# A change to a kernel

A Trainium2 kernel in raw Bass. Each change is traced through the code before it is run; then its result is given, and at the end why.

## The inputs

From the reference program:

~~~python
kernel_name = 'mk_metaformer_d4_conv_nchw384_r4_38385e'
~~~

The reference program's inputs, by name, type and shape:

~~~text
x: float32 [16, 96, 16, 16]
L0_conv_w_large: float32 [96, 1, 13, 13]
L0_conv_w_small: float32 [96, 1, 3, 3]
L0_conv_g_l: float32 [96]
L0_conv_b_l: float32 [96]
L0_conv_m_l: float32 [96]
L0_conv_v_l: float32 [96]
L0_conv_g_s: float32 [96]
L0_conv_b_s: float32 [96]
L0_conv_m_s: float32 [96]
L0_conv_v_s: float32 [96]
L0_conv_g_i: float32 [96]
L0_conv_b_i: float32 [96]
L0_conv_m_i: float32 [96]
L0_conv_v_i: float32 [96]
L0_ffn_gate_w: float32 [96, 4]
L0_ffn_gate_b: float32 [4]
L0_ffn_w1: float32 [4, 96, 384]
L0_ffn_b1: float32 [4, 384]
L0_ffn_w2: float32 [4, 384, 96]
L0_ffn_b2: float32 [4, 96]
L1_conv_Wq: float32 [96, 24]
L1_conv_q_scale: float32 [96]
L1_conv_q_bias: float32 [96]
L1_conv_Wk: float32 [96, 96]
L1_conv_k_scale: float32 [96]
L1_conv_k_bias: float32 [96]
L1_conv_Wv: float32 [192, 96]
L1_conv_v_scale: float32 [192]
L1_conv_v_bias: float32 [192]
L1_conv_Wp: float32 [24, 192]
L1_conv_p_scale: float32 [24]
L1_conv_p_bias: float32 [24]
L1_conv_Wo: float32 [96, 24]
L1_conv_o_scale: float32 [96]
L1_conv_o_bias: float32 [96]
L1_ffn_gate_w: float32 [96, 4]
L1_ffn_gate_b: float32 [4]
L1_ffn_w1: float32 [4, 96, 384]
L1_ffn_b1: float32 [4, 384]
L1_ffn_w2: float32 [4, 384, 96]
L1_ffn_b2: float32 [4, 96]
L2_conv_w_v: float32 [96, 1, 3, 3]
L2_conv_b_v: float32 [96]
L2_conv_w_q: float32 [96, 1, 3, 3]
L2_conv_b_q: float32 [96]
L2_conv_w_k: float32 [96, 1, 3, 3]
L2_conv_b_k: float32 [96]
L2_conv_w_off1: float32 [96, 1, 3, 3]
L2_conv_b_off1: float32 [96]
L2_conv_ln_g: float32 [96]
L2_conv_ln_b: float32 [96]
L2_conv_w_off2: float32 [2, 96]
L2_conv_w_out: float32 [96, 96]
L2_ffn_gate_w: float32 [96, 4]
L2_ffn_gate_b: float32 [4]
L2_ffn_w1: float32 [4, 96, 384]
L2_ffn_b1: float32 [4, 384]
L2_ffn_w2: float32 [4, 384, 96]
L2_ffn_b2: float32 [4, 96]
L3_conv_wq_dw: float32 [96, 1, 3, 3]
L3_conv_wq_bn_g: float32 [96]
L3_conv_wq_bn_b: float32 [96]
L3_conv_wq_bn_m: float32 [96]
L3_conv_wq_bn_v: float32 [96]
L3_conv_wq_pw: float32 [128, 96]
L3_conv_wkv_dw: float32 [96, 1, 3, 3]
L3_conv_wkv_bn_g: float32 [96]
L3_conv_wkv_bn_b: float32 [96]
L3_conv_wkv_bn_m: float32 [96]
L3_conv_wkv_bn_v: float32 [96]
L3_conv_wkv_pw: float32 [256, 96]
L3_conv_wo: float32 [96, 128]
L3_conv_bo: float32 [96]
L3_ffn_W1: float32 [384, 96]
L3_ffn_b1: float32 [384]
L3_ffn_W2: float32 [96, 384]
L3_ffn_b2: float32 [96]
~~~

## The kernel

This version passes the check below. Parts that the changes do not touch are left out, as marked.

~~~python
from contextlib import ExitStack
import numpy as np
import concourse.bass as bass
from concourse import mybir
F32 = mybir.dt.float32
F32R = mybir.dt.float32r
ALU = mybir.AluOpType
ACT = mybir.ActivationFunctionType
AX = mybir.AxisListType
P = 128
C = 96
CB = C + 1
NI = 16
SIDE = 16
PIX = SIDE * SIDE
NT = NI * PIX // P
HALF = C // 2
KL, KS = 13, 3
GC = P // SIDE
NG = C // GC
NE, HID = 4, 4 * C
KC = HID // P
GT = 4
# ... lines 24 to 30 left out
def wait(eng, sem, count):
    if isinstance(count, int) and count <= 0:
        return
    eng.wait_ge(sem, count)
class Chain:
    def __init__(self, eng, sem, start=0):
        self.eng, self.sem, self.start, self.n = eng, sem, start, 0
    def sync(self, ins):
        ins.then_inc(self.sem, 1)
        self.n += 1
        self.eng.wait_ge(self.sem, self.start + self.n)
def layernorm_stats(dve, chain, tiles, stats, mean, var, eps, rows=P):
    n = len(tiles)
    for j, tile in enumerate(tiles):
        last = dve.bn_stats(stats[0:rows, j, :], tile)
    chain.sync(last)
    s = stats[0:rows, 0:n, :]
    dve.tensor_tensor(mean[0:rows, 0:n], s[:, :, 1], s[:, :, 4], ALU.subtract)
    chain.sync(dve.tensor_tensor(var[0:rows, 0:n], s[:, :, 2], s[:, :, 5], ALU.add))
    dve.scalar_tensor_tensor(out=mean[0:rows, 0:n], in0=mean[0:rows, 0:n], scalar=0.25,
                             in1=mean[0:rows, 0:n], op0=ALU.mult, op1=ALU.mult)
    chain.sync(dve.tensor_scalar(var[0:rows, 0:n], var[0:rows, 0:n], 1.0 / C, eps, ALU.mult, ALU.add))
    chain.sync(dve.tensor_tensor(var[0:rows, 0:n], var[0:rows, 0:n], mean[0:rows, 0:n], ALU.add))
def layernorm_apply(dve, chain, tiles, outs, stats, mean, rstd, rows=P):
    n = len(tiles)
    s = stats[0:rows, 0:n, :]
    chain.sync(dve.tensor_tensor(mean[0:rows, 0:n], s[:, :, 1], s[:, :, 4], ALU.add))
    chain.sync(dve.tensor_scalar(mean[0:rows, 0:n], mean[0:rows, 0:n], 0.5, None, ALU.mult))
    for j, (tile, out) in enumerate(zip(tiles, outs)):
        last = dve.tensor_scalar(out, tile, mean[0:rows, j:j + 1], rstd[0:rows, j:j + 1],
                                 ALU.subtract, ALU.mult)
    return last
class Scope:
    def __init__(self, nc, ctx, tag):
        self.nc, self.ctx, self.tag = nc, ctx, tag
    def sb(self, name, shape, dtype=F32):
        return self.ctx.enter_context(self.nc.sbuf_tensor(f"{self.tag}_{name}", shape, dtype))
    def psum(self, name, shape):
        return self.ctx.enter_context(self.nc.psum_tensor(f"{self.tag}_{name}", shape, F32))
    def sem(self, name):
        return self.nc.alloc_semaphore(name=f"{self.tag}_{name}")
# ... lines 72 to 74 left out
def load_weights(sp, T, A):
    def moe_weights(n):
        for t, name in zip(T["moe"][n], ("w1", "w2", "gw", "b2")):
            sp.dma_start(t[tuple(slice(None) for _ in t.shape)], A[f"{name}_{n}"]).then_inc(T["moe_in"][n], 16)
    moe_weights(0)
    for name in LATE:
        t = T[name]
        if name == "l3_wkv":
            sp.dma_start(t[:, 0:2 * INNER], A[name]).then_inc(T["late_in"], 16)
        else:
            sp.dma_start(t[tuple(slice(None) for _ in t.shape)], A[name]).then_inc(T["late_in"], 16)
    moe_weights(1)
    moe_weights(2)
class WeightWork:
    def __init__(self, s, T, bank):
        self.T, self.bank = T, bank
# ... lines 91 to 96 left out
        self.rs_done, self.mu_in, self.centred, self.signs = (
            s.sem(n) for n in ("rs_done", "mu_in", "centred", "signs"))
    def w2_groups(self, k):
        return self.w2[:, k, 0:QG * (C // QG)].rearrange("p (g r) -> p g r", g=QG)
    def dve_sums(self, dve, chain):
        T, rs, mu = self.T, self.rs, self.mu
# ... lines 103 to 112 left out
        dve.tensor_reduce(rs[0:C, 0, :], g1, AX.X, ALU.add)
        for k in range(KC):
            chain.sync(dve.tensor_reduce(mu[:, 0, :], self.w2_groups(k), AX.X, ALU.add))
# ... lines 116 to 142 left out
        dve.tensor_tensor(sg[0:C, 0, :], sg[0:C, 0, :], w1[0:C, :], ALU.subtract)
        chain.sync(dve.tensor_tensor(sg[:, 1, 0:KC * C], sg[:, 1, 0:KC * C], w2f, ALU.subtract))
        dve.tensor_tensor(w1[0:C, :], w1[0:C, :], sg[0:C, 0, :], ALU.add)
        dve.tensor_tensor(w2f, w2f, sg[:, 1, 0:KC * C], ALU.add)
# ... lines 147 to 153 stand in the diff
        band_s = s.sb("band_s", [P, NG, KS, SIDE])
        full = s.sb("full", [P, NG * KL, GC, SIDE])
        bn = s.sb("bn", [P, 4, 3, NG])
        inv = s.sb("inv", [P, 3, NG])
        shift = s.sb("shift", [P, 3, NG])
        eye = s.sb("eye", [P, SIDE])
        eyes = s.sb("eyes", [P, NG, SIDE])
        own = s.sb("own", [P, GC])
        mhalf = s.sb("mhalf", [P, 3 * NG])
        stats = s.sb("stats", [P, NT, 6])
        mean = s.sb("mean", [P, NT])
        var = s.sb("var", [P, NT])
# ... lines 166 to 185 stand in the diff
        @block.sync
        def _(sp):
            for h in range(2):
                half = slice(h * SIDE, (h + 1) * SIDE)
# ... lines 190 to 208 stand in the diff
            pool.wait_ge(mhalf_set, 1)
            pool.wait_ge(v_eps, 1)
            pool.tensor_tensor(inv[:, :, :], shift[:, :, :], mhalf[:, :].rearrange("p (k g) -> p k g", k=3),
                               ALU.pow).then_inc(bn_pow, 1)
            for h in range(2):
                half = slice(h * SIDE, (h + 1) * SIDE)
                pool.wait_ge(ln_var, h + 1)
                pool.tensor_tensor(rstd[:, half], var[:, half], mhalf[:, 0:SIDE], ALU.pow).then_inc(ln_rstd, 1)
        @block.scalar
        def _(act):
            act.dma_start(bn[:, :, :, :], A["bn"]).then_inc(bn_in, 16)
            act.dma_start(band[:, :, :, :], A["band"]).then_inc(w_in, 16)
            act.dma_start(band_s[:, :, :, :], A["band_s"]).then_inc(w_in, 16)
            act.dma_start(eye[:, :], A["eye"]).then_inc(w_in, 16)
            act.dma_start(own[:, :], A["own"]).then_inc(w_in, 16)
            def fill(chunk):
                groups = slice(chunk * FG, (chunk + 1) * FG)
                rows = slice(chunk * FG * KL, (chunk + 1) * FG * KL)
                for k in range(GC):
                    last = act.activation(full[:, rows, k, :], band[:, groups, :, :].rearrange("p g r x -> p (g r) x"),
                                          ACT.Copy, scale=own[:, k:k + 1])
                last.then_inc(full_done, 1)
            act.wait_ge(band_done, 1)
            fill(0)
            for g2 in range(NG // 2):
                act.wait_ge(turned, g2 + 1)
                act.activation(xt[:, 2 * g2:2 * g2 + 2, :, :].rearrange("p g i r -> p (g i r)"), tp[g2 % 2][:, :],
                               ACT.Copy).then_inc(xt_done, 1)
            act.wait_ge(band_done, 2)
            fill(1)
            for g in range(NG):
                act.wait_ge(conv_done, g + 1)
                if g >= 2:
                    act.wait_ge(back_done, g - 1)
                act.activation(conv[:, g % 2, :], cp[g % 2][:, 0:PIX], ACT.Identity,
                               bias=shift[:, 0, g:g + 1]).then_inc(conv_out, 1)
                if g in (1, 3):
                    fill(2 + g // 2)
            work.act_signs(act)
        @block.vector
        def _(dve):
            chain = Chain(dve, dve_step)
            dve.wait_ge(bn_in, 16)
            chain.sync(dve.tensor_scalar(shift[:, :, :], bn[:, 3, :, :], BN_EPS, None, ALU.add))
            dve.sem_inc(v_eps, 1)
            tiles = [x0[:, t, :] for t in range(NT)]
            halves = [slice(h * SIDE, (h + 1) * SIDE) for h in range(2)]
            for h, half in enumerate(halves):
                dve.wait_ge(x0_in[h], 16)
                layernorm_stats(dve, chain, tiles[half], stats[:, half, :], mean[:, half], var[:, half], 1e-6)
# ... lines 259 to 265 left out
            dve.wait_ge(w_in, 64)
            def merge_bands(lo, hi):
                gs, n = slice(lo, hi), hi - lo
# ... lines 269 to 272 left out
                chain.sync(dve.tensor_tensor(eyes[:, gs, :], eye[:, :].unsqueeze(1).broadcast_to([P, n, SIDE]),
# ... lines 274 to 281 left out
            for h, half in enumerate(halves):
                dve.wait_ge(ln_rstd, h + 1)
                layernorm_apply(dve, chain, tiles[half], [xn[:, h, :, t] for t in range(SIDE)],
                                stats[:, half, :], mean[:, half], rstd[:, half]).then_inc(xn_done, 1)
# ... lines 286 to 306 stand in the diff
            pe.wait_ge(ident_in, 16)
            pe.wait_ge(xn_done, 2)
            for g2 in range(NG // 2):
                if g2 >= 2:
                    pe.wait_ge(xt_done, g2 - 1)
                for k in range(4):
                    g, h = 2 * g2 + k // 2, k % 2
                    last = pe.transpose(tp[g2 % 2][:, k * P:(k + 1) * P], xn[:, h, GC * g:GC * (g + 1), :]
                                        .rearrange("p c x -> p (c x)"), ident[:, :])
# ... lines 316 to 329 left out
            def turn_back(g):
                pe.wait_ge(conv_out, g + 1)
                if g >= 2:
                    pe.wait_ge(back_out, g - 1)
                for h in range(2):
                    last = pe.transpose(bp[g % 2][:, h * P:(h + 1) * P], conv[:, g % 2, h * P:(h + 1) * P],
                                        ident[:, :])
                last.then_inc(back_done, 1)
            conv_group(0)
            for g in range(NG):
                if g + 1 < NG:
                    conv_group(g + 1)
                turn_back(g)
                if g == NG - 4:
                    work.pe_means(pe)
def moe(nc, T, A, layer):
    w1, w2, gw, b2 = T["moe"][layer]
    X, ident = T["X"], T["ident"]
    STEPS = NT // GT
    UPS = 4
    with ExitStack() as ctx:
        s = Scope(nc, ctx, f"moe{layer}")
        w1h = s.sb("w1h", [CB, NE * KC, P], F32R)
        w1l = s.sb("w1l", [CB, NE * KC, P], F32R)
        xn = s.sb("xn", [P, GT, C])
# ... lines 355 to 374 left out
        names = ("consts", "var_done", "rstd_done", "logit_done", "exp_done", "dve_step", "xn_done", "turned",
                 "xt_done", "xl_done", "w_high", "w_low", "gates_in", "gates_read", "up_done", "hid_done",
                 "down_done", "added")
        (consts, var_done, rstd_done, logit_done, exp_done, dve_step, xn_done, turned, xt_done, xl_done, w_high,
         w_low, gates_in, gates_read, up_done, hid_done, down_done, added) = (s.sem(n) for n in names)
        block = ctx.enter_context(nc.Block())
        def steps(eng, step):
            step(0, 0, False)
            with eng.Fori(1, STEPS // 2) as i:
                step(2 * i - 1, 1, False)
                step(2 * i, 0, False)
# ... lines 386 to 391 stand in the diff
            pool.memset(euler[:, :], float(np.e)).then_inc(consts, 1)
            pool.wait_ge(consts, 1)
            pool.memset(xt[C:CB, :, :], 1.0).then_inc(consts, 1)
            pool.wait_ge(consts, 2)
            def rstd_of(g):
                pool.wait_ge(var_done, g + 1)
                pool.tensor_tensor(rstd[:, :], var[:, :], mhalf[:, :], ALU.pow).then_inc(rstd_done, 1)
            def exp_of(g):
                pool.wait_ge(logit_done, g + 1)
                pool.tensor_tensor(prob[:, :, :], euler[:, :].rearrange("p (t e) -> p t e", e=NE),
                                   logit[:, :, :], ALU.pow).then_inc(exp_done, 1)
            with pool.Fori(0, STEPS) as g:
                rstd_of(g)
                exp_of(g)
        @block.vector
        def _(dve):
            STATS, APPLY, GATES = 4, 2, 15
            EACH = STATS + APPLY + GATES + 2 * NE
            def stats_of(g, chain):
                layernorm_stats(dve, chain, [X[:, GT * g + j, :] for j in range(GT)], stats, mean, var, 1e-5)
                dve.sem_inc(var_done, 1)
            def apply_of(g, chain):
                wait(dve, rstd_done, g + 1)
                wait(dve, turned, g)
                layernorm_apply(dve, chain, [X[:, GT * g + j, :] for j in range(GT)],
                                [xn[:, j, :] for j in range(GT)], stats, mean, rstd).then_inc(xn_done, 1)
# ... lines 418 to 421 left out
            def gates_of(g, p, chain):
# ... lines 423 to 425 left out
                chain.sync(dve.tensor_reduce(smax[:, :], scores, AX.X, ALU.max))
# ... lines 427 to 432 left out
                chain.sync(dve.tensor_reduce(smax[:, :], prob[:, :, :], AX.X, ALU.add))
# ... lines 434 to 449 left out
                chain.sync(dve.tensor_reduce(smax[:, :], best, AX.X, ALU.add))
# ... lines 451 to 453 left out
            def bias_sums(g, p, chain):
                for e in range(NE):
                    for j in range(GT):
                        x = X[:, GT * g + j, :]
# ... lines 458 to 460 left out
            def expert_sum(g, p, e, chain):
                wait(dve, down_done, NE * g + e + 1)
                for j in range(GT):
                    x = X[:, GT * g + j, :]
# ... lines 465 to 467 left out
                dve.sem_inc(added, 1)
# ... lines 469 to 495 left out
        @block.scalar
        def _(act):
            def gelus(g, e):
                for k in range(KC):
                    n = e * KC + k
                    if k == 0:
                        wait(act, down_done, NE * (g - 1) + e + 1)
                    wait(act, up_done, NE * KC * g + n + 1)
                    act.activation(hid[:, n, :], up[n % UPS][:, :], ACT.Gelu).then_inc(hid_done, 1)
            def turned_out(g, p):
                wait(act, turned, g + 1)
                act.activation(xh[0:C, p, :], tp[0:C, :], ACT.Copy)
                act.activation(xt[0:C, p, :], tp[0:C, :], ACT.Copy).then_inc(xt_done, 1)
            act.wait_ge(T["moe_in"][layer], 64)
            act.wait_ge(consts, 2)
            act.activation(xh[C:CB, :, :], xt[C:CB, :, :], ACT.Copy)
            act.activation(xl[C:CB, :, :], xt[C:CB, :, :], ACT.Copy, scale=0.0)
            act.activation(expert(w1h, 0), expert(w1, 0), ACT.Copy).then_inc(w_high, 1)
            turned_out(0, 0)
            for e in range(1, NE):
                act.activation(expert(w1h, e), expert(w1, e), ACT.Copy).then_inc(w_high, 1)
            gelus(0, 0)
            def step(g, p, last):
                gelus(g, 1)
                gelus(g, 2)
                if not last:
                    turned_out(g + 1, 1 - p)
                gelus(g, 3)
                if not last:
                    gelus(g + 1, 0)
            steps(act, step)
        @block.tensor
        def _(pe):
            def turn(g):
                wait(pe, xn_done, g + 1)
                wait(pe, xt_done, g)
                for j in range(GT):
                    last = pe.transpose(tp[0:C, j * P:(j + 1) * P], xn[:, j, :], ident[:, :])
# ... lines 534 to 551 left out
            def downs(g, e):
                wait(pe, hid_done, NE * KC * g + (e + 1) * KC)
                wait(pe, added, NE * g + e - 1)
# ... lines 555 to 573 left out
            pe.wait_ge(T["moe_in"][layer], 64)
# ... lines 575 to 579 left out
def l1_attention(nc, T, A):
    X, ident = T["X"], T["ident"]
    H, NB = HEADS, NI
# ... lines 583 to 586 left out
    with ExitStack() as ctx:
        s = Scope(nc, ctx, "l1c")
        wqk, wv, wpt, sp_, wo, wx, low, sel = (T[f"l1_{n}"] for n in
                                               ("wqk", "wv", "wpt", "sp", "wo", "wx", "low", "sel"))
# ... lines 591 to 594 left out
        xn = s.sb("xn", [P, 2, 2, P])
# ... lines 596 to 608 left out
        stats = s.sb("stats", [P, NT, 6])
        diff = s.sb("diff", [P, NT])
        mean = s.sb("mean", [P, NT])
        var = s.sb("var", [P, NT])
        rstd = s.sb("rstd", [P, NT])
        mhalf = s.sb("mhalf", [P, NT])
# ... lines 615 to 618 left out
        unit_bank = (m1, m2, m1)
        names = ("consts", "vs_ones", "w_scaled", "w2_in", "w2_done", "sel_done", "w_high", "w_low", "var_done",
                 "rstd_done", "dve_step", "xn_in", "xn_done", "tok_in", "xi_done", "x_high", "xl_done", "x_low",
                 "unit_in", "unit_high", "unit_done", "v_in", "v_done", "scored", "maxed", "spread", "nm_in", "nm_high",
# ... lines 623 to 629 stand in the diff
            g, lo = h // 2, KS3 * (h % 2)
            unit, col = (kind, g * PIX) if g < 2 else (2, kind * PIX)
            return qk[lo:lo + KS3, b % RQ, unit, col:col + PIX]
        @block.gpsimd
        def _(pool):
            pool.memset(mhalf[:, :], -0.5).then_inc(S["consts"], 1)
            pool.memset(vs[:, :, :, :], 1.0).then_inc(S["vs_ones"], 1)
            pool.wait_ge(S["consts"], 1)
            def rstd_of(n, part):
                pool.wait_ge(S["var_done"], n + 1)
                pool.tensor_tensor(rstd[:, part], var[:, part], mhalf[:, part], ALU.pow).then_inc(S["rstd_done"], 1)
            rstd_of(0, slice(0, FIRST))
            def twice(b):
                wait(pool, S["xn_in"], b + 1)
                wait(pool, S["x_low"], b - 1)
                pool.tensor_copy(xn[:, b % 2, :, C:CT], xn[:, b % 2, :, C - DS:C]).then_inc(S["xn_done"], 1)
            def tokens_low(b):
                r = b % RX2
                wait(pool, S["x_high"], b + 1)
                pool.tensor_tensor(xl[:, r, :], xi[:, b % RX, :], xs[:, r, :].bitcast(F32), ALU.subtract
                                   ).then_inc(S["xl_done"], 1)
                wait(pool, S["xl_done"], b + 1)
                pool.tensor_copy(xs[C:CT, r, :], xl[C:CT, r, :].bitcast(F32)).then_inc(S["x_low"], 1)
            for st in range(-4, NB):
                if live(st + 4):
                    twice(st + 4)
                if live(st + 3):
# ... lines 657 to 663 stand in the diff
            def ln_stats(lo, hi):
                for t in range(lo, hi):
                    last = dve.bn_stats(stats[:, t, :], X[:, t, :])
                chain.sync(last)
                part = slice(lo, hi)
                d, m, v, q = diff[:, part], mean[:, part], var[:, part], stats[:, part, :]
                dve.tensor_tensor(d, q[:, :, 1], q[:, :, 4], ALU.subtract)
                dve.tensor_tensor(m, q[:, :, 1], q[:, :, 4], ALU.add)
                chain.sync(dve.tensor_tensor(v, q[:, :, 2], q[:, :, 5], ALU.add))
                dve.scalar_tensor_tensor(out=d, in0=d, scalar=0.25, in1=d, op0=ALU.mult, op1=ALU.mult)
                dve.tensor_scalar(m, m, 0.5, None, ALU.mult)
                chain.sync(dve.tensor_scalar(v, v, 1.0 / C, 1e-6, ALU.mult, ALU.add))
# ... lines 676 to 682 stand in the diff
                    last = dve.tensor_scalar(xn[:, b % 2, t, 0:C], X[:, n, :], mean[:, n:n + 1], rstd[:, n:n + 1],
                                             ALU.subtract, ALU.mult)
                last.then_inc(S["xn_in"], 1)
            def row_max(b, k):
# ... lines 687 to 689 left out
                for i in range(2):
                    last = dve.tensor_reduce(nmax[:, :, 0, 2 * k + i], sc_ps[i][:, :].rearrange("p (t m) -> p t m", t=2),
                                             AX.X, ALU.max, negate=True)
# ... lines 693 to 702 left out
            def unit_low(b, n):
# ... lines 704 to 706 left out
                for c in range(2) if n == 2 else (slice(0, 2),):
                    cols = slice(c * PIX, (c + 1) * PIX) if n == 2 else slice(0, 2 * PIX)
# ... lines 709 to 713 left out
            def norm_heads(b):
# ... lines 715 to 718 left out
                for t in range(2):
                    half = slice(t, 2 * H, 2)
                    last = dve.scalar_tensor_tensor(out=ro[:, t, :].rearrange("p (h d) -> p h d", h=H),
                                                    in0=o[:, half, 0:DH], scalar=0.0,
                                                    in1=rinv[:, half].unsqueeze(2).broadcast_to([P, H, DH]),
                                                    op0=ALU.max, op1=ALU.mult)
                last.then_inc(S["ro_done"], 1)
            def add_out(b):
                wait(dve, S["y_in"], b + 1)
                x = X[:, 2 * b:2 * b + 2, :].rearrange("p t c -> p (t c)")
                dve.scalar_tensor_tensor(out=x, in0=m2[:, 0:2 * C], scalar=0.0, in1=x, op0=ALU.max, op1=ALU.add
                                         ).then_inc(S["added"], 1)
            chain.sync(dve.memset(xn[:, :, :, CT:P], 0.0))
# ... lines 732 to 737 stand in the diff
            ln_apply(0)
            dve.wait_ge(S["w_high"], 1)
            dve.scalar_tensor_tensor(out=wl[:, :, :, :].rearrange("p a g n -> p (a g n)"),
                                     in0=wh[:, :, :, :].rearrange("p a g n -> p (a g n)").bitcast(F32), scalar=-1.0,
# ... lines 742 to 748 left out
            for st in range(-2, NB + 2):
# ... lines 750 to 761 left out
                if live(st + 1):
                    row_max(st + 1, 2)
                    spread(st + 1)
# ... lines 765 to 771 stand in the diff
                    add_out(st - 1)
        @block.scalar
        def _(act):
            def tokens_out(b):
# ... lines 776 to 831 left out
        @block.tensor
        def _(pe):
# ... lines 834 to 839 left out
            def turn_tokens(b):
# ... lines 841 to 843 left out
                for t in range(2):
                    last = pe.transpose(m3[:, t * P:(t + 1) * P], xn[:, b % 2, t, :], ident[:, :])
                last.then_inc(S["tok_in"], 1)
            def unit(b, n):
                if n == 0:
                    wait(pe, S["w_low"], 1)
                    wait(pe, S["x_low"], b + 1)
                    wait(pe, S["unit_done"], 3 * b)
                elif n == 1:
                    wait(pe, S["added"], b - 3)
# ... lines 854 to 879 left out
            def turned_scores(b, k):
# ... lines 881 to 884 left out
                for m in range(2):
                    cols = slice(m * PIX, (m + 1) * PIX)
# ... lines 887 to 890 left out
                    for i in range(2):
                        rows = slice(KS3 * i, KS3 * (i + 1))
                        last = pe.matmul(st_ps[i][:, cols], selr[rows, 2 * k + i, :], nms[rows, :],
# ... lines 894 to 911 left out
            def turn_heads(b):
                wait(pe, S["ro_done"], b + 1)
                wait(pe, S["unit_done"], min(3 * (b + 3) + 2, 3 * NB))
                for a in range(2):
                    for t in range(2):
                        last = pe.transpose(m2[0:C, a * PIX + t * P:a * PIX + (t + 1) * P],
                                            ro[:, t, a * C:(a + 1) * C], ident[:, :])
                last.then_inc(S["ht_in"], 1)
            def turn_maxima(b):
# ... lines 921 to 923 left out
                for t in range(2):
                    last = pe.transpose(m3[:, t * P:(t + 1) * P], nmax[:, t, :, :].rearrange("p r n -> p (r n)"),
                                        ident[:, :])
                last.then_inc(S["nm_in"], 1)
            def mix(b):
                wait(pe, S["ht_done"], b + 1)
                for t in range(2):
                    half = slice(t * P, (t + 1) * P)
                    y = m2[:, t * C:(t + 1) * C]
                    pe.matmul(y, xi[0:CT + 1, b % RX, half], wx[:, :], start=True, stop=False)
                    pe.matmul(y, rt[:, 0, half], w2[:, 0, :], start=False, stop=False)
                    last = pe.matmul(y, rt[:, 1, half], w2[:, 1, :], start=False, stop=True)
# ... lines 936 to 982 left out
def l2_sample(nc, T, A, R):
    X, ident = T["X"], T["ident"]
    Q, K, V = R["Q"], R["K"], R["V"]
    TAPS = KS * KS
    with ExitStack() as ctx:
# ... lines 988 to 990 left out
        xn = s.sb("xn", [P, 2, C])
# ... lines 992 to 1011 left out
        tp, qp, kp, op, fp, gp, vp, sp_ = (s.psum(n, [P, 512]) for n in
                                           ("tp", "qp", "kp", "op", "fp", "gp", "vp", "sp"))
        names = ("consts", "tap_done", "diag_done", "var_done", "rstd_done", "ovar_done", "orstd_done", "dve_step",
# ... lines 1015 to 1017 left out
        S = {n: s.sem(n) for n in names}
        block = ctx.enter_context(nc.Block())
        @block.gpsimd
        def _(pool):
            pool.memset(xp[:, :, :, :], 0.0)
            pool.memset(off[:, :], 0.0)
            pool.memset(on[:, :], 0.0)
            pool.memset(mhalf[:, :], -0.5).then_inc(S["consts"], 1)
            pool.wait_ge(S["consts"], 1)
            pool.memset(diag[C:P, :, :, :], 0.0).then_inc(S["consts"], 1)
            pool.wait_ge(S["consts"], 2)
            def tokens_rstd(b):
                wait(pool, S["var_done"], b + 1)
                pool.tensor_tensor(rstd[:, :], var[:, :], mhalf[:, :], ALU.pow).then_inc(S["rstd_done"], 1)
            def offsets_rstd(b):
                wait(pool, S["ovar_done"], b + 1)
                pool.tensor_tensor(orstd[0:KPIX, :], ovar[0:KPIX, :], mhalf[0:KPIX, 0:1], ALU.pow
                                   ).then_inc(S["orstd_done"], 1)
            tokens_rstd(0)
            with pool.Fori(0, NI - 1) as b:
                offsets_rstd(b)
                tokens_rstd(b + 1)
            offsets_rstd(NI - 1)
# ... lines 1041 to 1050 left out
        @block.vector
        def _(dve):
            def ln_stats(b, chain):
                layernorm_stats(dve, chain, [X[:, 2 * b + t, :] for t in range(2)], stats, mean, var, 1e-6)
                dve.sem_inc(S["var_done"], 1)
            def ln_apply(b, chain):
                wait(dve, S["rstd_done"], b + 1)
                wait(dve, S["turned"], b)
                layernorm_apply(dve, chain, [X[:, 2 * b + t, :] for t in range(2)], [xn[:, t, :] for t in range(2)],
# ... lines 1060 to 1071 left out
            def body(b, p, last):
# ... lines 1073 to 1075 left out
                for t in range(1, TAPS):
# ... lines 1077 to 1081 left out
                    if t == TAPS_A:
# ... lines 1083 to 1088 left out
                        if not last:
                            ln_stats(b + 1, chain)
# ... lines 1091 to 1102 left out
            ln_stats(0, chain)
            ln_apply(0, chain)
            for w in range(3):
                for t in range(TAPS):
                    ins = dve.tensor_scalar(diag[0:C, w, t, :], ident[0:C, 0:C], taps[:, w, t:t + 1], None, ALU.mult)
# ... lines 1108 to 1112 left out
        def _(act):
# ... lines 1114 to 1163 left out
        def _(pe):
# ... lines 1165 to 1191 left out
            def body(b, p, last):
# ... lines 1193 to 1200 left out
                pe.transpose(fp[:, 0:C], off[:, :], ident[0:C, 0:C]).then_inc(S["on_in"], 1)
# ... lines 1202 to 1206 left out
                pe.transpose(fp[0:C, 0:P], on[:, :], ident[:, :]).then_inc(S["og_in"], 1)
# ... lines 1208 to 1220 left out
def l2_mix(nc, T, A, R):
    X, ident = T["X"], T["ident"]
    Q, K, V = R["Q"], R["K"], R["V"]
    with ExitStack() as ctx:
# ... lines 1225 to 1241 left out
        S = {n: s.sem(n) for n in names}
        block = ctx.enter_context(nc.Block())
        PARTS = [(g, j) for g in range(N3) for j in range(4)]
        def rows(t, g, j, n):
            return t[HC2 * j:HC2 * (j + 1), :, g, 0:n]
        def chans(t, g, j, n):
            return t[HC2 * g:HC2 * (g + 1), :, n * j:n * (j + 1)]
        @block.gpsimd
        def _(pool):
            for g, j in PARTS[0:6]:
                ins = pool.tensor_copy(rows(vr, g, j, KP), chans(V, g, j, KP))
            ins.then_inc(S["moved_pool"], 1)
        @block.vector
        def _(dve):
# ... lines 1256 to 1297 left out
        def _(act):
            for g, j in PARTS[5:]:
                ins = act.activation(rows(qr, g, j, QP), chans(Q, g, j, QP), ACT.Copy)
            ins.then_inc(S["moved_act"], 1)
            def scores_out(b, p):
                wait(act, S["at_in"], b + 1)
                wait(act, S["o_in"], b - 1)
                act.activation(at[:, p, :], ap_[p][0:HG * KP, 0:N3 * QP], ACT.Copy).then_inc(S["at_out"], 1)
            def outputs_out(b, p):
                wait(act, S["o_in"], b + 1)
                act.activation(orow[:, b, :, :], op[p][:, 0:N3 * QP].rearrange("p (g m) -> p g m", g=N3), ACT.Copy
                               ).then_inc(S["o_out"], 1)
            scores_out(0, 0)
            for b in range(1, 4):
                scores_out(b, b % 2)
                outputs_out(b - 1, (b - 1) % 2)
            with act.Fori(2, NI // 2) as i:
                scores_out(2 * i, 0)
                outputs_out(2 * i - 1, 1)
                scores_out(2 * i + 1, 1)
                outputs_out(2 * i, 0)
            outputs_out(NI - 1, 1)
            act.wait_ge(S["o_out"], NI)
            for g, j in PARTS[7:]:
                ins = act.activation(chans(oc, g, j, QP), rows(orow, g, j, QP), ACT.Copy)
            ins.then_inc(S["back_act"], 1)
        @block.tensor
        def _(pe):
# ... lines 1326 to 1380 left out
TG = GI * PIX // P
QB, Q_EPS = 128.0, 1e-5
def l3_conv(nc, T, A):
    X, ident = T["X"], T["ident"]
    TAPS = KS * KS
    VW = INNER + INNER + C
    with ExitStack() as ctx:
# ... lines 1388 to 1394 left out
        xn = s.sb("xn", [P, 2, C])
# ... lines 1396 to 1420 left out
        S = {n: s.sem(n) for n in names}
        block = ctx.enter_context(nc.Block())
# ... lines 1423 to 1431 left out
        def _(pool):
            pool.memset(xp[:, :, :, :], 0.0)
            pool.memset(ones[:, :], 1.0)
            pool.memset(mhalf[:, :], -0.5).then_inc(S["consts"], 1)
            pool.wait_ge(S["consts"], 1)
            pool.memset(diag[C:P, :, :], 0.0).then_inc(S["consts"], 1)
            pool.wait_ge(S["consts"], 2)
            pool.wait_ge(S["v_eps"], 1)
            pool.tensor_tensor(inv[:, :], shift[:, :], mhalf[0:C, :], ALU.pow).then_inc(S["bn_pow"], 1)
            with pool.Fori(0, NI) as b:
                pool.wait_ge(S["var_done"], b + 1)
                pool.tensor_tensor(rstd[:, :], var[:, :], mhalf[:, :], ALU.pow).then_inc(S["rstd_done"], 1)
                pool.wait_ge(S["xn_done"], b + 1)
                x = X[:, bass.ds(2 * b, 2), :]
                pool.tensor_tensor(x, x, bo[:, :].unsqueeze(1).broadcast_to([P, 2, C]), ALU.add
                                   ).then_inc(S["bias_done"], 1)
# ... lines 1448 to 1450 left out
        def _(dve):
            def ln_stats(b, chain):
                layernorm_stats(dve, chain, [X[:, 2 * b + t, :] for t in range(2)], stats, mean, var, 1e-6)
                dve.sem_inc(S["var_done"], 1)
            def ln_apply(b, chain):
                wait(dve, S["rstd_done"], b + 1)
# ... lines 1457 to 1530 left out
            dve.scalar_tensor_tensor(out=X[:, :, :].rearrange("p t c -> p (t c)"),
                                     in0=vw[:, :, :].rearrange("p t c -> p (t c)"), scalar=m0[:, 0:1],
                                     in1=X[:, :, :].rearrange("p t c -> p (t c)"), op0=ALU.mult, op1=ALU.add)
        @block.scalar
        def _(act):
# ... lines 1536 to 1579 left out
        @block.tensor
        def _(pe):
            def turn(b):
                wait(pe, S["xn_done"], b + 1)
                wait(pe, S["q_out"], b)
                for t in range(2):
                    ins = pe.transpose(tp[0:C, t * P:(t + 1) * P], xn[:, t, :], ident[:, :])
# ... lines 1587 to 1624 left out
            def turn_z(b):
                wait(pe, S["z_out"], b + 1)
                wait(pe, S["zt_out"], b)
                for t in range(2):
                    ins = pe.transpose(zp[:, t * P:(t + 1) * P], z[:, t, :], ident[:, :])
# ... lines 1630 to 1663 left out
def l3_ffn(nc, T, A, out):
    X, ident = T["X"], T["ident"]
# ... lines 1666 to 1668 left out
    with ExitStack() as ctx:
# ... lines 1670 to 1672 left out
        xn = s.sb("xn", [P, TG, C])
# ... lines 1674 to 1690 left out
        names = ("consts", "var_done", "rstd_done", "dve_step",
                 "xn_done", "turned", "xt_done", "up_in", "up_max", "up_out", "max_done", "max_in", "top_done",
                 "top_in", "gam_done", "clipped", "hid_done", "down_in", "y_read", "y_done", "stored")
        S = {n: s.sem(n) for n in names}
        block = ctx.enter_context(nc.Block())
        LIM = float(np.float32(QB - Q_EPS))
        TB = TOKS - 512
        @block.sync
        def _(sp):
            for g in range(QG):
                sp.wait_ge(S["y_done"], g + 1)
                sp.dma_start(out[:, TG * g:TG * (g + 1), :], y[:, :, :]).then_inc(S["stored"], 16)
            sp.dma_start(out[:, TG * QG:NT, :], X[:, TG * QG:NT, :]).then_inc(S["stored"], 16)
            sp.wait_ge(S["stored"], 16 * (QG + 1))
        @block.gpsimd
        def _(pool):
            pool.memset(inv_qb[:, :], 1.0 / QB)
            pool.memset(mhalf[:, :], -0.5).then_inc(S["consts"], 1)
            pool.wait_ge(S["consts"], 1)
            with pool.Fori(0, QG) as g:
                pool.wait_ge(S["var_done"], g + 1)
                pool.tensor_tensor(rstd[:, :], var[:, :], mhalf[:, :], ALU.pow).then_inc(S["rstd_done"], 1)
        @block.vector
        def _(dve):
            def ln(g, chain):
                tiles = [X[:, TG * g + j, :] for j in range(TG)]
                layernorm_stats(dve, chain, tiles, stats, mean, var, 1e-5)
                dve.sem_inc(S["var_done"], 1)
                wait(dve, S["rstd_done"], g + 1)
                wait(dve, S["turned"], g)
                layernorm_apply(dve, chain, tiles, [xn[:, j, :] for j in range(TG)], stats, mean, rstd
                                ).then_inc(S["xn_done"], 1)
            def up_maxima(g, ms):
                for m in ms:
                    wait(dve, S["up_in"], MS * g + m + 1)
                    dve.tensor_reduce(amax[:, m:m + 1], up[m % UPS][:, 0:(512, TB)[m % 2]], AX.X, ALU.max,
                                      apply_absolute_value=True).then_inc(S["up_max"], 1)
            def up_maximum(g, chain):
                wait(dve, S["up_max"], MS * (g + 1))
                chain.sync(dve.tensor_reduce(bmax[:, 0:1], amax[:, :], AX.X, ALU.max))
            def factors(g, chain):
                wait(dve, S["max_in"], g + 1)
                chain.sync(dve.tensor_reduce(top[:, :], gp[0:2, 0:P], AX.X, ALU.max))
                chain.sync(dve.tensor_scalar(tops[:, :], ident[0:2, 0:2], top[:, 0:1], None, ALU.mult))
# ... lines 1735 to 1750 left out
            def results(g, chain):
                wait(dve, S["down_in"], g + 1)
                wait(dve, S["stored"], 16 * g)
# ... lines 1754 to 1758 left out
                chain.sync(dve.tensor_reduce(bmax[:, 1:2], yf, AX.X, ALU.max, apply_absolute_value=True))
            def add_results(g, chain):
                chain.sync(dve.tensor_scalar(yf, yf, gam[:, 1:2], LIM, ALU.mult, ALU.min))
                x = X[:, TG * g:TG * (g + 1), :].rearrange("p t c -> p (t c)")
# ... lines 1763 to 1788 left out
        @block.scalar
        def _(act):
            def tokens_out(g):
                wait(act, S["turned"], g + 1)
                wait(act, S["up_in"], MS * g)
                act.activation(xt[0:C, 0:512], tp[0][0:C, :], ACT.Copy)
                act.activation(xt[0:C, 512:TOKS], tp[1][0:C, 0:TB], ACT.Copy).then_inc(S["xt_done"], 1)
            def ups_out(g):
                for m in range(MS):
                    wait(act, S["up_max"], MS * g + m + 1)
                    k, lo, n = m // 2, 512 * (m % 2), (512, TB)[m % 2]
                    act.activation(hid[:, g % 2, k, lo:lo + n], up[m % UPS][:, 0:n], ACT.Copy
                                   ).then_inc(S["up_out"], 1)
            tokens_out(0)
            ups_out(0)
            for g in range(QG):
                if g + 1 < QG:
                    tokens_out(g + 1)
                for k in range(KC):
                    wait(act, S["clipped"], KC * g + k + 1)
                    h = hid[:, g % 2, k, :]
                    act.activation(h, h, ACT.Gelu).then_inc(S["hid_done"], 1)
                if g + 1 < QG:
                    ups_out(g + 1)
        @block.tensor
        def _(pe):
            def top_in(g):
                wait(pe, S["max_done"], g + 1)
                wait(pe, S["gam_done"], g)
                pe.matmul(gp[0:2, 0:P], bmax[:, :], ident[:, :], start=True, stop=True).then_inc(S["max_in"], 1)
# ... lines 1819 to 1821 left out
            def turn(g):
                wait(pe, S["xn_done"], g + 1)
                wait(pe, S["xt_done"], g)
                for j in range(TG):
                    ins = pe.transpose(tp[j // 4][0:C, (j % 4) * P:(j % 4 + 1) * P], xn[:, j, :], ident[:, :])
# ... lines 1827 to 1858 left out
def build(nc, A, out):
    with ExitStack() as ctx:
        s = Scope(nc, ctx, "all")
        T = {"X": s.sb("X", [P, NT, C]), "ident": s.sb("ident", [P, P])}
        T["scratch"] = nc.dram_tensor("conv_scratch", [NT * P, C], F32).ap()
        T["moe"] = [(s.sb(f"w1_{n}", [CB, NE * KC, P]), s.sb(f"w2_{n}", [P, NE * KC, C]),
                     s.sb(f"gw_{n}", [CB, NE]), s.sb(f"b2_{n}", [P, NE, C])) for n in range(3)]
        for name in LATE:
# ... lines 1867 to 1872 stand in the diff
        moe(nc, T, A, 0)
        l1_attention(nc, T, A)
        moe(nc, T, A, 1)
        nc.clear_and_free_semaphores(nc.allocated_since(before))
        nc.all_engine_barrier()
        l2_conv(nc, T, A)
# ... lines 1879 to 1891 stand in the diff
        k = w.shape[-1]
        out = np.zeros((GC, SIDE, NG, k, SIDE), f)
        wg = w.reshape(NG, GC, k, k)
        for xi in range(SIDE):
# ... lines 1896 to 1899 left out
        return out.reshape(P, NG, k, SIDE)
    A["band"] = band(v["L0_conv_w_large"])
    A["band_s"] = band(v["L0_conv_w_small"])
    bn = np.stack([np.stack([v[f"L0_conv_{a}_{b}"] for b in "lsi"]) for a in "gbmv"])
    bn = np.transpose(bn.reshape(4, 3, NG, GC), (3, 0, 1, 2))
    A["bn"] = np.ascontiguousarray(np.repeat(bn, SIDE, axis=0))
    A["eye"] = np.tile(np.eye(SIDE, dtype=f), (GC, 1))
    A["own"] = np.repeat(np.eye(GC, dtype=f), SIDE, axis=0)
    for n in range(3):
        g = lambda name: v[f"L{n}_ffn_{name}"]
        w1 = np.concatenate([np.transpose(g("w1"), (1, 0, 2)).reshape(C, NE * HID), g("b1").reshape(1, -1)])
        A[f"w1_{n}"] = w1.reshape(CB, NE * KC, P)
        A[f"w2_{n}"] = np.ascontiguousarray(
            np.transpose(g("w2").reshape(NE * KC, P, C), (1, 0, 2)))
        A[f"gw_{n}"] = np.concatenate([g("gate_w"), g("gate_b").reshape(1, -1)])
        A[f"b2_{n}"] = np.ascontiguousarray(np.broadcast_to(g("b2")[None], (P, NE, C)))
    def stacked(w):
        w = w.reshape(w.shape[:-1] + (SG, 2, 1, KD))
        out = np.zeros(w.shape[:-4] + (SG, 2, KS3 // KD, KD), f)
        out[..., 0:3, :] = w
        return out.reshape(w.shape[:-4] + (SG, P))
    c = {k[8:]: a for k, a in v.items() if k.startswith("L1_conv_")}
    def rows(w, bias):
# ... lines 1923 to 1926 left out
    wq, wk = rows(c["Wq"].T, c["q_bias"]), rows(c["Wk"].T, c["k_bias"])
# ... lines 1928 to 1942 left out
    A["l1_wv"] = rows(c["Wv"].T, c["v_bias"])[0:CT + 1]
# ... lines 1944 to 1947 left out
    A["l1_wx"] = rows(c["Wo"].T, c["o_bias"])[0:CT + 1]
# ... lines 1949 to 1951 left out
    A["l2_taps"] = np.stack([c[f"w_{k}"].reshape(C, KS * KS) for k in kinds], axis=1)
# ... lines 1953 to 1958 left out
    px, py = np.arange(P) % SIDE, np.arange(P) // SIDE
# ... lines 1960 to 1963 left out
    A["l3_taps"] = np.stack([c["wq_dw"].reshape(C, KS * KS), c["wkv_dw"].reshape(C, KS * KS)], axis=1)
# ... lines 1965 to 1969 left out
    A["l3_mask"] = np.repeat(np.eye(L3H, dtype=f), L3D, axis=0)
    A["l3_w1"] = np.concatenate([v["L3_ffn_W1"].T, v["L3_ffn_b1"][None]])
    A["l3_w2"] = np.transpose(v["L3_ffn_W2"].T.reshape(KC, P, C), (1, 0, 2))
    A["l3_b2"] = np.broadcast_to(v["L3_ffn_b2"][None], (P, C))
    return {k: np.ascontiguousarray(a) for k, a in A.items()}
def kernel(**inputs):
# ... lines 1976 to 1979 left out
    A = {name: nc.dram_tensor(name, a.shape, F32, kind="ExternalInput").ap() for name, a in arrays.items()}
    out = nc.dram_tensor("out_tokens", (P, NT, C), F32, kind="ExternalOutput").ap()
    build(nc, A, out)
    y = run_bass_kernel_spmd(nc, [arrays], core_ids=[0]).results[0]["out_tokens"]
    return np.ascontiguousarray(y.reshape(P, NI, 2, C).transpose(1, 3, 2, 0).reshape(NI, C, SIDE, SIDE))
~~~

## The check

Each version is built for the chip and then run in the instruction-level simulator with its race detector on. The run must end, and the outputs must be finite and agree with the reference within bounds. A version can fail by a data race, a semaphore race, a deadlock, NaN or inf, wrong values, a read of memory that it has not written, or a refusal by the build. The simulator fills memory that was never written with NaN and refuses most reads of bytes that still belong to an earlier tile.

## Change 1, to the kernel above

~~~diff
--- before.py
+++ after.py
@@ -147,7 +147,7 @@
 def l0_conv(nc, T, A):
     with ExitStack() as ctx:
         s = Scope(nc, ctx, "l0c")
-        x0 = s.sb("x0", [P, NT, C])
+        x0 = T["X"]
         xn = s.sb("xn", [P, 2, C, SIDE])
         xt = s.sb("xt", [P, NG, NI, SIDE])
         band = s.sb("band", [P, NG, KL, SIDE])
@@ -166,20 +166,17 @@
         rstd = s.sb("rstd", [P, NT])
         conv = s.sb("conv", [P, 2, PIX])
         back = x0[:, :, :].rearrange("p (h x) c -> p h x c", h=2)
-        backB = xn[:, :, :, :].rearrange("p h c x -> p (h c x)").rearrange("p (t c) -> p t c", c=C)
         tp = [s.psum(f"tp{i}", [P, 512]) for i in range(2)]
         cp = [s.psum(f"cp{i}", [P, 512]) for i in range(2)]
         bp = [s.psum(f"bp{i}", [P, 512]) for i in range(2)]
         x0_in = [s.sem(f"x0_in{h}") for h in range(2)]
-        bn_in, w_in, res_in, ident_in = (s.sem(n) for n in ("bn_in", "w_in", "res_in", "ident_in"))
+        bn_in, w_in, ident_in = (s.sem(n) for n in ("bn_in", "w_in", "ident_in"))
         mhalf_set, v_eps, bn_pow, ln_var, ln_rstd = (s.sem(n) for n in
             ("mhalf_set", "v_eps", "bn_pow", "ln_var", "ln_rstd"))
         dve_step, band_done, full_done, xn_done = (s.sem(n) for n in
             ("dve_step", "band_done", "full_done", "xn_done"))
         turned, xt_done, conv_done, conv_out, back_done, back_out = (s.sem(n) for n in
             ("turned", "xt_done", "conv_done", "conv_out", "back_done", "back_out"))
-        stored = [[s.sem(f"stored{k}{h}") for h in range(2)] for k in range(2)]
-        reread = [[s.sem(f"reread{k}{h}") for h in range(2)] for k in range(2)]
         FG = 3
         work = WeightWork(s, T, tp[0])
         block = ctx.enter_context(nc.Block())
@@ -190,19 +187,7 @@
                 sp.dma_start(x0[:, half, :], A["x_rows"][:, half, :]).then_inc(x0_in[h], 16)
             sp.dma_start(T["ident"][:, :], A["ident"]).then_inc(ident_in, 16)
             sp.wait_ge(w_in, 64)
-            sp.dma_start(T["X"][:, :, :], A["x_tokens"]).then_inc(res_in, 16)
             load_weights(sp, T, A)
-            for k in range(2):
-                chans = slice(k * HALF, (k + 1) * HALF)
-                sp.wait_ge(back_out, (k + 1) * NG // 2)
-                rows = [T["scratch"][h * (NI // 2) * PIX:(h + 1) * (NI // 2) * PIX, chans] for h in range(2)]
-                for h in range(2):
-                    sp.dma_start(rows[h].rearrange("(p x) c -> p x c", x=SIDE), back[:, h, :, chans]
-                                 ).then_inc(stored[k][h], 16)
-                for h in range(2):
-                    sp.wait_ge(stored[k][h], 16)
-                    sp.dma_start(backB[:, h * NT // 2:(h + 1) * NT // 2, chans],
-                                 rows[h].rearrange("(t p) c -> p t c", p=P)).then_inc(reread[k][h], 16)
         @block.gpsimd
         def _(pool):
             pool.memset(mhalf[:, :], -0.5).then_inc(mhalf_set, 1)
@@ -286,21 +271,14 @@
             merge_bands(FG, NG)
             for g in range(NG):
                 dve.wait_ge(back_done, g + 1)
-                dve.tensor_copy(back[:, :, :, GC * g:GC * (g + 1)],
-                                bp[g % 2][:, 0:PIX].rearrange("p (h c x) -> p h x c", h=2, x=SIDE)
-                                ).then_inc(back_out, 1)
+                x = back[:, :, :, GC * g:GC * (g + 1)]
+                dve.tensor_tensor(x, bp[g % 2][:, 0:PIX].rearrange("p (h c x) -> p h x c", h=2, x=SIDE), x, ALU.add
+                                  ).then_inc(back_out, 1)
                 if g == NG - 7:
                     work.dve_sums(dve, chain)
                 if g == NG - 3:
                     work.dve_centre(dve, chain)
             work.dve_binarise(dve, chain)
-            dve.wait_ge(res_in, 16)
-            for k in range(2):
-                chans = slice(k * HALF, (k + 1) * HALF)
-                for h in range(2):
-                    dve.wait_ge(reread[k][h], 16)
-                    x = T["X"][:, h * NT // 2:(h + 1) * NT // 2, chans]
-                    dve.tensor_tensor(x, x, backB[:, h * NT // 2:(h + 1) * NT // 2, chans], ALU.add)
         @block.tensor
         def _(pe):
             ident = T["ident"]
@@ -386,6 +364,16 @@
             step(STEPS - 1, 1, True)
         def expert(t, e):
             return t[:, e * KC:(e + 1) * KC, :]
+        if layer == 0:
+            @block.sync
+            def _(sp):
+                for h in range(2):
+                    half = slice(h * NT // 2, (h + 1) * NT // 2)
+                    rows = T["scratch"][h * (NI // 2) * PIX:(h + 1) * (NI // 2) * PIX, :]
+                    sp.wait_ge(added, NE * STEPS // 2 * (h + 1))
+                    sp.dma_start(rows.rearrange("(p x) c -> p x c", x=SIDE), X[:, half, :]).then_inc(T["stored"][h], 16)
+                    sp.wait_ge(T["stored"][h], 16)
+                    sp.dma_start(X[:, half, :], rows.rearrange("(t p) c -> p t c", p=P)).then_inc(T["reread"][h], 16)
         @block.gpsimd
         def _(pool):
             pool.memset(mhalf[:, :], -0.5)
@@ -623,7 +611,7 @@
                  "nm_done", "st_in", "exped", "valued", "ro_done", "ht_in", "ht_done", "y_in", "added")
         S = {n: s.sem(n) for n in names}
         block = ctx.enter_context(nc.Block())
-        FIRST = 8
+        FIRST, SECOND = 8, NT // 2
         def live(b):
             return 0 <= b < NB
         def operand(kind, b, h):
@@ -657,7 +645,10 @@
                     tokens_low(st + 3)
                 if st == -2:
                     pool.wait_ge(S["x_low"], 2)
-                    rstd_of(1, slice(FIRST, NT))
+                    rstd_of(1, slice(FIRST, SECOND))
+                if st == 0:
+                    pool.wait_ge(S["x_low"], 4)
+                    rstd_of(2, slice(SECOND, NT))
         @block.vector
         def _(dve):
             chain = Chain(dve, S["dve_step"])
@@ -676,7 +667,7 @@
                 chain.sync(dve.tensor_tensor(v, v, d, ALU.add))
                 dve.sem_inc(S["var_done"], 1)
             def ln_apply(b):
-                wait(dve, S["rstd_done"], 1 if 2 * b < FIRST else 2)
+                wait(dve, S["rstd_done"], 1 + (2 * b >= FIRST) + (2 * b >= SECOND))
                 wait(dve, S["tok_in"], b - 1)
                 for t in range(2):
                     n = 2 * b + t
@@ -732,6 +723,7 @@
             dve.memset(xn[:, :, :, CT:CT + 1], 1.0)
             dve.memset(nmax[:, :, :, :], 0.0)
             dve.memset(pbx[:, :], 0.0)
+            dve.wait_ge(T["reread"][0], 16)
             ln_stats(0, FIRST)
             dve.tensor_scalar(wpt[:, :], wpt[:, :], sp_[:, 0:1], None, ALU.mult)
             dve.tensor_copy(pbx[:, CT:CT + 1], sp_[:, 1:2]).then_inc(S["w_scaled"], 1)
@@ -765,7 +757,10 @@
                 if live(st + 2):
                     unit_low(st + 2, 2)
                 if st == -2:
-                    ln_stats(FIRST, NT)
+                    ln_stats(FIRST, SECOND)
+                if st == 0:
+                    dve.wait_ge(T["reread"][1], 16)
+                    ln_stats(SECOND, NT)
                 if live(st + 1):
                     maxima_low(st + 1)
                 if live(st - 1):
@@ -1867,6 +1862,8 @@
             shape = list(A[name].shape)
             T[name] = s.sb(name, [C, 2 * INNER + C] if name == "l3_wkv" else shape)
         T["late_in"] = s.sem("late_in")
+        T["stored"] = [s.sem(f"stored{h}") for h in range(2)]
+        T["reread"] = [s.sem(f"reread{h}") for h in range(2)]
         T["moe_in"] = [s.sem(f"moe_in{n}") for n in range(3)]
         before = nc.snapshot_sems()
         l0_conv(nc, T, A)
@@ -1879,13 +1876,11 @@
         moe(nc, T, A, 2)
         l3_conv(nc, T, A)
         l3_ffn(nc, T, A, out)
-def tokens(x):
-    return np.ascontiguousarray(np.transpose(x.reshape(NI, C, 2, P), (3, 0, 2, 1)).reshape(P, NT, C))
 def layouts(v):
     f = np.float32
     v = {k: np.asarray(a) for k, a in v.items()}
     x = v["x"]
-    A = {"x_tokens": tokens(x), "ident": np.eye(P, dtype=f)}
+    A = {"ident": np.eye(P, dtype=f)}
     A["x_rows"] = np.ascontiguousarray(
         np.transpose(x.reshape(2, 8, C, SIDE, SIDE), (1, 3, 0, 4, 2)).reshape(P, NT, C))
     def band(w):
~~~

### Trace

1. Hunks in order.
   - l0 buffers: `x0 = T["X"]`. `backB`, `res_in`, and the l0 `stored` and `reread` semaphores go.
   - l0 sync: the X load from `x_tokens` and the scratch round trip go.
   - l0 vector: `tensor_copy` out of `bp` becomes `tensor_tensor(x, bp, x, ADD)`. The tail of waits and adds goes.
   - moe: for layer 0 a sync program waits on `added`, stores half of X to `scratch`, waits, and reloads it in token order.
   - l1: `SECOND = 16`. There is a third `rstd_of`, a new threshold in `ln_apply`, a wait on `reread[0]`, and at `st == 0` a wait on `reread[1]` plus `ln_stats(16, 32)`.
   - build: four semaphores are made before `before`.
   - layouts: `tokens` and `x_tokens` go.

2. Layout algebra. `x_rows` is `x.reshape(2, 8, C, 16, 16)` transposed by (1,3,0,4,2). Partition p = 16*i + y and tile t = 16*h + x, with image 8h+i. The store view `(p x) c` puts a token at row p*16+x = 256*i + 16*y + x inside half h, whose base is h*8*256 = 2048h. The reload view `(t p) c` gives t = row // 128 and p = row % 128, so 16 tiles per half. Image 8h+i lands in tiles 16h+2i and 16h+2i+1, which is the order the final `reshape(P, NI, 2, C)` expects. Each half permutes into itself, so reloading half 0 cannot overwrite half 1.

3. Is layer 0 of moe indifferent to token order? Its normalisation is per partition and tile over C, gates are per token, and `expert_sum` works on `X[:, GT*g+j, :]`. No printed line mixes tokens, so the permutation commutes with it.

4. l0 addition. The result used to be tokens(x) + permuted conv. Now it is rows(x) + conv in rows, permuted later. Group g touches channels 8g to 8g+7. For g = 0 these are 0..7, for g = 5 they are 40..47, and for g = 11 they are 88..95. Each is written once and none is read by another group. `x` as input still holds the loaded image, because before the loop only the two DMAs write X, and DVE waits `x0_in[h]` at 16 for both halves. The residual is therefore added exactly once.

5. Operand rules for that instruction. One input is in PSUM and one in SBUF; the limit is one PSUM tensor input, so it holds. All are fp32. The X pattern has steps (1536, 96, 1) with counts (2, 16, 8), and the first two fold into one. The PSUM pattern has steps (128, 1, 16), three free dims, which fits the 3-D patterns of this instruction form. The output equals the second input exactly, element for element, and the Trainium skill gives `tensor_tensor` no split two-port mode, so the overlap is harmless.

6. Earlier readers of X in l0 are `bn_stats` and `layernorm_apply` on DVE. The first add waits `back_done` 1, which depends through conv and turns on `pe.wait_ge(xn_done, 2)`, and `xn_done` rises at completion of the last apply of each half. That closes the write after read.

7. Removed waits in l0. `res_in` guarded only the X load, which no longer exists. The `reread` waits guarded `backB`, also gone. sp's wait on `back_out` guarded its store. PE's `wait_ge(back_out, g - 1)` remains and protects `bp[g % 2]`: at g = 11 it needs 10. `sp.wait_ge(w_in, 64)` and `ident_in` remain.
   Do the last adds finish before moe reads X? Group 11's add is followed on DVE by the chained `dve_binarise` work. `chain.sync` waits on a later DVE instruction, and DVE is strict FIFO; the block boundary follows. The old tail likewise wrote X last, without any increment.

8. moe sync program, numbers: STEPS = 8 and NE = 4, so `NE * STEPS // 2 * (h + 1)` is 16, then 32. `expert_sum(g, e)` ends with `dve.sem_inc(added, 1)`, and PE's `NE * g + e - 1` confirms the numbering. At 16 the groups g = 0..3 have all their sums, tiles 0..15. At 32 all tiles are done. The maximum is 32, so the second wait can be met.

9. Is `sem_inc` early relative to the write to X? A standalone increment is no completion signal unless a wait or a drain on its engine covers the write first. Lines 465 to 467 are left out. `EACH = STATS + APPLY + GATES + 2 * NE` counts eight chain steps per group beyond the others, which fits one in each of `bias_sums` and `expert_sum` per expert. A chain step waits on its own completion, so this supports the sum being finished before the increment. The order of `bias_sums` against the sums of the same group is in 469 to 495, which are not printed.

10. Who touches half 0 of X after 16? Stats and applies for g ≥ 4, bias and expert sums for g ≥ 4: all tiles 16 and up. Reads for g ≤ 3 by `layernorm_apply` came earlier, since xn for that group feeds the matmuls behind its sums. The printed ACT, PE and pool lines read no X. DMA and DVE touch disjoint bytes.

11. DMA order. Store h, then `sp.wait_ge(T["stored"][h], 16)`, then reload h. The full 16 means all data landed, so both the read of X and the write of scratch are complete before the reload. Each semaphore serves one DMA, so no other increment can meet the wait. The scratch rows for h = 0 and 1 are disjoint.

12. Reload to consumer. The reload of half 1 may be in flight when l1 starts. DVE waits `reread[0]` before `ln_stats(0, 8)`. `ln_stats(8, 16)` at st = -2 also sits in half 0. `reread[1]` is waited at st = 0 before `ln_stats(16, 32)`. `ln_apply(8)`, the first to read tile 16, needs `rstd_done` 3, which follows from that third call. `add_out(st - 1)` writes tiles 16 and 17 at st = 9. All printed X accesses in l1 are on DVE after its wait.

13. Is `rstd_done` consistent? `1 + (2b >= 8) + (2b >= 16)`: b = 3 needs 1, b = 4 needs 2, b = 7 needs 2, b = 8 needs 3, b = 15 needs 3. Pool's three calls wait `var_done` 1, 2, 3 and give exactly 3. Column slices 0:8, 8:16 and 16:32 cover NT without overlap.

14. Deadlock between pool and DVE at st = 0? Pool finishes `twice(4)` and `tokens_low(3)`, so `x_low` reaches 4 and its self-wait is met. It then waits `var_done` 3. DVE gives that after `unit_low(2, 2)`, whose low tokens come from pool's st = -1. Work for st = 0 that was not live at st = -2, such as `row_max(1, 2)`, concerns smaller b. At st = -2 the same placement worked with `unit_low(0, 2)` and `x_low` 2, and the lookahead is relative to st. `reread[1]` depends on sp alone, which depends on nothing in l1. No cycle appears, though DVE lines 750 to 761 and most PE lines are hidden.

15. Semaphores and space. The four shared ones precede `nc.snapshot_sems()`, so the clear after moe 1 leaves them alone, and both rereads were consumed by then. Nine l0 semaphores go and four come. l0 loses a 12 KiB per-partition buffer. `tokens` has no other printed caller.

16. Weighing. No printed line yields a fault. The riskiest new access is the store of X half 0 while DVE continues in the loop; `sp.wait_ge(added, NE * STEPS // 2 * (h + 1))` closes it, with the chain step in `expert_sum` inferred from EACH. Second is the in-flight reload into l1, closed by the two waits on `reread`. The forecast is that the version passes.

Verdict before the run: it passes the check (chance of passing: 86 in 100).

### Result

The version passed the check.

## Why change 1 passed

A near version deadlocked:

~~~text
DeadlockException: Deadlock detected!
simulate(): machine quiescent with 24 timeline(s) still parked — deadlock:
  core 0 I-2232: parked on SemWait { wait: SyncWait { sync_type: semaphore, id: 161, ant_name: Some("l1c_xn_in"), wait_mode: sem_ge_imm, wait_value: Some(3), wait_reg: None }, receive_overhead_ns: 8 }
  core 0 I-2378: parked on SemWait { wait: SyncWait { sync_type: semaphore, id: 159, ant_name: Some("l1c_rstd_done"), wait_mode: sem_ge_imm, wait_value: Some(2), wait_reg: None }, receive_overhead_ns: 11 }
[cut]
~~~

From that version to this one:

~~~diff
--- before.py
+++ after.py
@@ -612,5 +612,5 @@
         S = {n: s.sem(n) for n in names}
         block = ctx.enter_context(nc.Block())
-        FIRST, SECOND = 4, NT // 2
+        FIRST, SECOND = 8, NT // 2
         def live(b):
             return 0 <= b < NB
~~~

The easiest place to break is the split of the l1 statistics. At st = -2 Pool first runs `twice(st + 4)`, which is `twice(2)` and waits `xn_in` 3. Only later in that trip does it reach `rstd_of(1, slice(FIRST, SECOND))`. The third `xn_in` comes from `ln_apply(2)` on DVE, so `ln_apply(2)` must not need the second `rstd_done`. `FIRST, SECOND = 8, NT // 2` ensures this: 2b = 4 is below 8, so the wait asks for 1. First to need 2 is b = 4, and Pool's `twice(4)` stands at st = 0, after `rstd_of(1)`. First to need 3 is b = 8; `twice(8)` stands at st = 4, after `rstd_of(2)` at st = 0.

The near version has FIRST = 4, so `ln_apply(2)` waits `rstd_done` 2. The message prints both halves of the circle: `l1c_xn_in` at 3, likely Pool's `twice(2)`, and `l1c_rstd_done` at 2, likely DVE's `ln_apply(2)`. Pool's program order alone closes the cycle, wherever the left-out lines place that apply. The rule comes from the code: an engine parked on a wait never reaches its own later increment.

The half reloads are separately held by the `added` wait, `stored` at 16 and the two `reread` waits. The simulator pass leaves the chip unproved.

The trace in hindsight. The forecast was right. Steps 8, 11 and 12 carry the reload's ordering, and steps 13 and 14 look at the new three-part split. The gap is in steps 13 and 14: the thresholds 1, 2 and 3 are counted, but never set against Pool's order of `twice(st + 4)` before `rstd_of`, the very order on which the near version hangs. Step 14 leans instead on "the same placement worked". It rests on left-out lines for the DVE schedule, and step 9 infers the chain step in `expert_sum` from `EACH`; the result settles both for the simulator only.

To carry over. When statistics are split into parts inside a software pipeline, find for each part the first block that needs its count, and check that the producing engine reaches that increment before its own wait on that block's output.
